# Pacing of the expert-weight ring loads on the sync queue in phase B

A Trainium2 kernel in raw Bass for eight cores, reviewed for correctness before it was run.

## The reference

~~~python
import numpy as np
import jax
import jax.numpy as jnp
def _softmax(x, axis=-1):
    return jax.nn.softmax(x, axis=axis)
def _gelu(x):
    return jax.nn.gelu(x, approximate=True)
def _silu(x):
    return jax.nn.silu(x)
def _sigmoid(x):
    return jax.nn.sigmoid(x)
def _layernorm(x, axis=-1, eps=1e-5):
    m = jnp.mean(x, axis=axis, keepdims=True)
    v = jnp.var(x, axis=axis, keepdims=True)
    return (x - m) / jnp.sqrt(v + eps)
def _scatter_add(tgt, idx, src, axis=0):
    return tgt.at[idx].add(src)
def _segment_sum(src, seg, n):
    return jax.ops.segment_sum(src, seg, n)
kernel_name = 'mk_seq_preln_d1_jaxref_1024_1d2050'
def setup_inputs(seed: int = 0):
    np.random.seed(seed)
    _w = jnp.asarray
    def _L0_attn_setup():
        import jax, jax.numpy as jnp
        import numpy as np
        import math
        from functools import partial
        N_HEAD = 16
        CHUNK = 64
        key = jax.random.key(seed)
        ks = jax.random.split(key, 5)
        B, T, D = (4, 4096, 1024)
        s = 0.02
        return {'x': jax.random.normal(ks[0], (B, T, D), jnp.float32), 'Wq': jax.random.normal(ks[1], (D, D), jnp.float32) * s, 'Wk': jax.random.normal(ks[2], (D, D), jnp.float32) * s, 'Wv': jax.random.normal(ks[3], (D, D), jnp.float32) * s, 'Wo': jax.random.normal(ks[4], (D, D), jnp.float32) * s, 'alpha_raw': jnp.zeros((1, N_HEAD, 1, 1), jnp.float32), 'beta_raw': jnp.zeros((1, N_HEAD, 1, 1), jnp.float32)}
    _L0_attn_in = _L0_attn_setup()
    def _L0_ffn_setup():
        import jax, jax.numpy as jnp
        import numpy as np
        DM, NE, ES, ESZ = (1024, 16, 4, 64)
        BATCH, SEQ = (8, 2048)
        key = jax.random.key(seed)
        k = jax.random.split(key, 5)
        scale = 0.02
        return {'x': jax.random.normal(k[0], (BATCH, SEQ, DM), dtype=jnp.float32), 'controller': jax.random.normal(k[1], (DM, NE, ES), dtype=jnp.float32) * scale, 'f1': jax.random.normal(k[2], (DM, NE, ES, ESZ), dtype=jnp.float32) * scale, 'f2': jax.random.normal(k[3], (NE, ES, ESZ, DM), dtype=jnp.float32) * scale, 'bias': jax.random.normal(k[4], (NE, ES, ESZ), dtype=jnp.float32) * scale}
    _L0_ffn_in = _L0_ffn_setup()
    _d = {
        "L0_attn_x": _L0_attn_in["x"],
        "L0_attn_Wq": _L0_attn_in["Wq"],
        "L0_attn_Wk": _L0_attn_in["Wk"],
        "L0_attn_Wv": _L0_attn_in["Wv"],
        "L0_attn_Wo": _L0_attn_in["Wo"],
        "L0_attn_alpha_raw": _L0_attn_in["alpha_raw"],
        "L0_attn_beta_raw": _L0_attn_in["beta_raw"],
        "L0_ffn_controller": _L0_ffn_in["controller"],
        "L0_ffn_f1": _L0_ffn_in["f1"],
        "L0_ffn_f2": _L0_ffn_in["f2"],
        "L0_ffn_bias": _L0_ffn_in["bias"],
    }
    _x0 = _d["L0_attn_x"]
    _d["L0_attn_x"] = jax.random.normal(jax.random.fold_in(jax.random.key(seed), 1), (16, 2048, 1024), dtype=_x0.dtype)
    del _x0
    return _d
def reference(L0_attn_x, L0_attn_Wq, L0_attn_Wk, L0_attn_Wv, L0_attn_Wo, L0_attn_alpha_raw, L0_attn_beta_raw, L0_ffn_controller, L0_ffn_f1, L0_ffn_f2, L0_ffn_bias):
    def _L0_attn_ref(x, Wq, Wk, Wv, Wo, alpha_raw, beta_raw):
        import jax, jax.numpy as jnp
        import numpy as np
        import math
        from functools import partial
        N_HEAD = 16
        CHUNK = 64
        B, T, D = x.shape
        H, C = (N_HEAD, CHUNK)
        DH = D // H
        N = T // C
        def proj(W):
            return (x @ W.T).reshape(B, T, H, DH).transpose(0, 2, 1, 3)
        q = proj(Wq)
        k = proj(Wk)
        v = proj(Wv)
        k = k / jnp.maximum(jnp.linalg.norm(k, axis=-1, keepdims=True), 1e-12)
        alpha = jax.nn.sigmoid(alpha_raw) * 0.5
        beta = jax.nn.sigmoid(beta_raw) * 2.0
        def chunks(a):
            return a.reshape(B, H, N, C, DH).transpose(2, 0, 1, 3, 4)
        qc_all, kc_all, vc_all = (chunks(q), chunks(k), chunks(v))
        mask = jnp.triu(jnp.ones((C, C), bool), 1)
        scale = 1.0 / math.sqrt(DH)
        def t_step(M, kv):
            k_t, v_t = kv
            Mk = jnp.einsum('bhde,bhe->bhd', M, k_t)
            forget = Mk[..., :, None] * k_t[..., None, :]
            write = v_t[..., :, None] * k_t[..., None, :]
            return (M - alpha * forget + beta * write, None)
        def chunk_step(M, qkv):
            qi, ki, vi = qkv
            scores = jnp.einsum('bhid,bhjd->bhij', qi, ki) * scale
            scores = jnp.where(mask, -jnp.inf, scores)
            attn = jax.nn.softmax(scores, axis=-1)
            attn_out = jnp.einsum('bhij,bhjd->bhid', attn, vi)
            mem_out = jnp.einsum('bhid,bhde->bhie', qi, M)
            chunk_out = attn_out + 0.1 * mem_out
            kv = (jnp.moveaxis(ki, 2, 0), jnp.moveaxis(vi, 2, 0))
            M, _ = jax.lax.scan(t_step, M, kv)
            return (M, chunk_out)
        M0 = jnp.zeros((B, H, DH, DH), x.dtype)
        _, outs = jax.lax.scan(chunk_step, M0, (qc_all, kc_all, vc_all))
        out = outs.transpose(1, 0, 3, 2, 4).reshape(B, T, D)
        return out @ Wo.T
    def _L0_ffn_ref(x, controller, f1, f2, bias):
        import jax, jax.numpy as jnp
        import numpy as np
        DM, NE, ES, ESZ = (1024, 16, 4, 64)
        BATCH, SEQ = (8, 2048)
        ne = controller.shape[1]
        d = x.shape[-1]
        grouped = x.reshape(x.shape[:-2] + (-1, ne, d))
        logits = jnp.einsum('...btd,des->...btes', grouped, controller)
        tie = jnp.linspace(0.0, 1e-06, ne, dtype=logits.dtype).reshape(ne, 1, 1)
        logits = logits + tie
        perm = (logits == jnp.max(logits, axis=-3, keepdims=True)).astype(x.dtype)
        sel = jnp.einsum('...btd,...btes->...besd', grouped, perm)
        inner = jax.nn.relu(jnp.einsum('...besd,desf->...besf', sel, f1) + bias)
        inter = jnp.einsum('...besf,esfd->...besd', inner, f2)
        out = jnp.einsum('...besd,...btes->...btd', inter, perm)
        return out.reshape(x.shape)
    x = L0_attn_x
    x = x + _L0_attn_ref(_layernorm(x, axis=-1), L0_attn_Wq, L0_attn_Wk, L0_attn_Wv, L0_attn_Wo, L0_attn_alpha_raw, L0_attn_beta_raw)
    x = x + _L0_ffn_ref(_layernorm(x, axis=-1), L0_ffn_controller, L0_ffn_f1, L0_ffn_f2, L0_ffn_bias)
    return x
~~~

## The kernel before

This version passed the check below.

Parts that the change does not touch are left out, as marked.

~~~python
import numpy as np
from contextlib import ExitStack
import concourse.bass as bass
import concourse.mybir as mybir
from concourse.bass_utils import run_bass_kernel_spmd
F32 = mybir.dt.float32
BF16 = mybir.dt.bfloat16
AF = mybir.ActivationFunctionType
ALU = mybir.AluOpType
AX = mybir.AxisListType.X
NCORE = 8
TC = 4096
D = 1024
NH = 16
NT = 32
NCONST = 16 * 14
PREP = 13
NY = 8
NR = 10
NPRE = 4
class Signal:
    def __init__(self, sem):
# ... lines 23 to 30 left out
def build_nc():
    nc = bass.Bass("TRN2", target_bir_lowering=False)
    ap = {}
    def din(name, shape):
        ap[name] = nc.dram_tensor(name, shape, F32, kind="ExternalInput").ap()
# ... lines 36 to 53 left out
    out_h = nc.dram_tensor("out", [TC, D], F32, kind="ExternalOutput").ap()
    x1_d = nc.dram_tensor("x1d", [TC, D], BF16, kind="Internal").ap()
    f1_d = nc.dram_tensor("f1d", [4096, D], BF16, kind="Internal").ap()
    f2_d = nc.dram_tensor("f2d", [4096, D], BF16, kind="Internal").ap()
    with ExitStack() as ctx:
        def sb(stack, name, shape, dt=BF16):
            return stack.enter_context(nc.sbuf_tensor(name, shape, dt))
        def ps(stack, name, shape, dt=F32):
            return stack.enter_context(nc.psum_tensor(name, shape, dt))
        def sem(name):
            return ctx.enter_context(nc.semaphore(name))
# ... lines 65 to 109 left out
def phase_a(nc, ctx, sb, ps, sem, env):
# ... lines 111 to 155 left out
    s_pw = sem("s_pw")
    s_w = sem("s_w")
    s_ph = sem("s_ph")
    s_h = sem("s_h")
# ... lines 160 to 175 left out
    with ExitStack() as pa:
# ... lines 177 to 204 left out
        A = [sb(pa, f"A{k}", [128, 1024]) for k in range(5)]
        AI = [sb(pa, f"AI{k}", [128, 1024]) for k in range(6)]
        B = [sb(pa, f"B{k}", [128, 1024]) for k in range(5)]
        W = [sb(pa, f"W{k}", [128, 1024]) for k in range(2)]
        Wf = sb(pa, "Wf", [128, 1024])
        RHS = sb(pa, "RHS", [128, 1024])
# ... lines 211 to 213 left out
        PT = [sb(pa, f"PT{b}", [128, 1024]) for b in range(2)]
# ... lines 215 to 427 left out
        def pe(t):
# ... lines 429 to 536 left out
            def factor(u, k):
                if 6 * u + k > 0:
                    t.wait_ge(s_w, 6 * u + k)
                t.wait_ge(s_ai, 6 * u + k + 1)
                for h in range(NH):
# ... lines 542 to 549 left out
            def state_h(e):
                t.wait_ge(s_w, 6 * e + 6)
                t.wait_ge(s_rhs, e + 1)
                t.wait_ge(s_o, e + 1)
# ... lines 554 to 698 left out
        def dve(v):
# ... lines 700 to 713 left out
                                ALU.subtract, ALU.mult).then_inc(s_xn, 1)
            def plus_eye(u, k):
                if k == 0:
                    v.wait_ge(s_mask, 2 * u + 1)
                else:
                    v.wait_ge(s_a, 4 * u + k)
                v.tensor_tensor(heads(AI[k][:, :]), heads(A[k][:, :]), by_mask(eye2), ALU.add).then_inc(s_ai, 1)
            def factor(u, k):
                v.wait_ge(s_pw, 6 * u + k + 1)
                v.tensor_copy((Wf if k == 5 else W[k % 2])[:], psW[:, 0:1024]).then_inc(s_w, 1)
            def x1_half(e, hf):
                if hf == 0:
                    if e > 1:
                        v.wait_ge(s_x1st[e % 2], 32 * (e // 2))
                v.wait_ge(s_pwo, 2 * e + hf + 1)
                v.tensor_add(x1_sb[e % 2][:, hf * 512:hf * 512 + 512], xbuf(e)[:, hf * 512:hf * 512 + 512],
                             (psD0, psD1)[hf][:, :]).then_inc(s_x1, 1)
            prep = Signal(s_prep)
            prep.on(v.memset(ones3[:], 1.0))
            prep.on(v.memset(cst[:, 0:1], 1e-5))
            stats(0)
            normal(0)
            prep.on(v.memset(onesblk[:], 0.0))
            prep.on(v.memset(H_sb[:], 0.0))
            prep.on(v.memset(M_sb[:], 0.0))
            zero = prep.on(v.memset(Ms_sb[:], 0.0))
            v.wait_ge(s_prep, zero)
            prep.on(v.memset(onesblk[0:64, 0:64], 1.0))
            prep.on(v.memset(onesblk[64:128, 64:128], 1.0))
            for i in range(-1, NT + 3):
                u, e = i - 2, i - 3
                proj = 0 <= i < NT
                solve = 0 <= u < NT
                ends = 0 <= e < NT
                if ends:
                    v.wait_ge(s_pa, 5 * e + 5)
                    v.tensor_tensor(heads(AI[5][:, :])[:, :, 0:32], heads(psX)[:, :, 0:32],
                                    eye2[:, 0:32].unsqueeze(1).broadcast_to([128, 16, 32]), ALU.add).then_inc(s_ai, 1)
                    factor(e, 3)
                    factor(e, 4)
                    factor(e, 5)
                if solve:
                    plus_eye(u, 0)
                    plus_eye(u, 1)
                if ends:
                    v.wait_ge(s_ph, e + 1)
                    v.tensor_add(H_sb[:], H_sb[:], psY).then_inc(s_h, 1)
                if proj:
                    v.wait_ge(s_sq, i + 1)
                    v.reduce_sum(kss[:, :].unsqueeze(2), heads(sq_sb[:, :]), axis=AX).then_inc(s_kss, 1)
                    v.wait_ge(s_kss, i + 1)
                    v.tensor_scalar_max(kss[:], kss[:], 1e-24).then_inc(s_kmax, 1)
                if solve:
                    plus_eye(u, 2)
                if ends:
                    v.wait_ge(s_pm, e + 1)
                    if e > 0:
                        v.wait_ge(s_ms, e)
                    v.tensor_add(M_sb[:], M_sb[:], psY).then_inc(s_m, 1)
                if i + 1 < NT:
                    v.wait_ge(s_tx, i + 2)
                    v.tensor_copy(xn_fm[(i + 1) % 2][:], psT).then_inc(s_xfm, 1)
                if solve:
                    v.wait_ge(s_pkh, u + 1)
                    v.tensor_add(RHS[:, :].rearrange("p (b a c) -> p b a c", b=2, a=8),
                                 v_tm[u % 3][:, :].rearrange("p (a b c) -> p b a c", a=8, b=2),
                                 psY.rearrange("p (b a c) -> p b a c", b=2, a=8)).then_inc(s_rhs, 1)
                if i + 2 < NT:
                    stats(i + 2)
                if solve:
                    plus_eye(u, 3)
                    factor(u, 0)
                if i + 2 < NT:
                    normal(i + 2)
                if proj:
                    v.wait_ge(s_tk, i + 1)
                    v.tensor_copy(k_fm[i % 3][:], psT).then_inc(s_kfm, 1)
                if solve:
                    factor(u, 1)
                if i == -1:
                    v.wait_ge(s_esig, 1)
                    plus = prep.on(v.tensor_scalar_add(ab_sb[:, :], ab_sb[:, :], 1.0))
                    v.wait_ge(s_prep, plus)
                    sig = prep.on(v.reciprocal(ab_sb[:, :], ab_sb[:, :]))
                    v.wait_ge(s_prep, sig)
                    prep.on(v.tensor_scalar_mul(nega[:], ab_sb[:, 0:8], -0.5))
                    prep.on(v.tensor_scalar_mul(b01[:], ab_sb[:, 8:16], 0.2))
                    v.wait_ge(s_const, NCONST)
                    prep.on(v.tensor_copy(heads(AI[5][:, :]), by_mask(eye2)))
                    assert prep.n == PREP
                if solve:
                    factor(u, 2)
                if proj:
                    v.wait_ge(s_tq, i + 1)
                    v.tensor_copy(q_fm[i % 3], psT1).then_inc(s_qfm, 1)
                if i == NT + 2:
                    choice_norm(v, env, 0)
                    choice_norm(v, env, 1)
                    choice_stats(v, env, 2)
                if ends:
                    x1_half(e, 0)
                if i == NT + 1:
                    choice_stats(v, env, 0)
                if i == NT + 2:
                    choice_stats(v, env, 3)
                if ends:
                    x1_half(e, 1)
                if solve:
                    plus_eye(u, 4)
                if i == NT + 1:
                    choice_stats(v, env, 1)
                if i == NT + 2:
                    choice_norm(v, env, 2)
                    choice_norm(v, env, 3)
        with nc.Block() as block:
            block.gpsimd(pool)
            block.sync(sync)
            block.scalar(act)
            block.tensor(pe)
            block.vector(dve)
def phase_b(nc, ctx, sb, ps, sem, env):
    x1_d, out_h = env["x1_d"], env["out_h"]
    f1_d, f2_d = env["f1_d"], env["f2_d"]
    ident_bf, ones3, y_sb = env["ident_bf"], env["ones3"], env["y_sb"]
    s_x, s_stat, s_ln, s_y = env["s_yx"], env["s_ystat"], env["s_yln"], env["s_y"]
    tie_sb, ctrl_sb, bias_sb, gmask_sb = env["tie_sb"], env["ctrl_sb"], env["bias_sb"], env["gmask_sb"]
    s_ty = sem("b_ty")
    s_yf = sem("b_yf")
    s_log = sem("b_log")
    s_max = sem("b_max")
    s_perm = sem("b_perm")
    s_tp = sem("b_tp")
    s_permT = sem("b_permT")
    s_psel = sem("b_psel")
    s_tps = sem("b_tps")
    s_pselT = sem("b_pselT")
    s_pg = sem("b_pg")
    s_ga = sem("b_ga")
    s_gv = sem("b_gv")
    s_w = [sem(f"b_w{r}") for r in range(NR)]
    s_pf1 = sem("b_pf1")
    s_relu = sem("b_relu")
    s_pf2 = sem("b_pf2")
    s_iv = sem("b_iv")
    s_ia = sem("b_ia")
    s_xs = [sem(f"b_xs{b}") for b in range(4)]
    s_pt = sem("b_pt")
    s_sv = sem("b_sv")
    s_sa = sem("b_sa")
    s_psc = sem("b_psc")
    s_outf = sem("b_outf")
    s_out = [sem(f"b_out{b}") for b in range(3)]
    with ExitStack() as pb:
        R = sb(pb, "R", [128, 65536])
        ring = sb(pb, "ring", [128, NR * 2048])
        pselT_sb = sb(pb, "pselT_sb", [128, 4096])
        yf_sb = [sb(pb, f"yf{b}", [128, 1024]) for b in range(2)]
        psel_sb = [sb(pb, f"psel{b}", [128, 256]) for b in range(3)]
        perm_sb = sb(pb, "perm_sb", [64, 128])
        permT_sb = sb(pb, "permT_sb", [128, 64])
        mx_sb = sb(pb, "mx_sb", [64, 8], F32)
        inner_sb = [sb(pb, f"inner{b}", [128, 128]) for b in range(2)]
        P = [ps(pb, f"P{b}", [128, 1024]) for b in range(4)]
        psYT = P[2][:, 0:512].bitcast(BF16)
        psL = P[2][0:64, 512:640]
        psPT = P[3][:, 512:1024].bitcast(BF16)[:, 0:64]
        psST = P[3][:, 0:512].bitcast(BF16)[:, 0:256]
        psF = [P[3][:, 0:128], P[3][:, 512:640]]
        rows_ps = [P[2][:, 0:512].bitcast(BF16), P[2][:, 512:1024].bitcast(BF16),
                   P[3][:, 0:512].bitcast(BF16), P[3][:, 512:1024].bitcast(BF16)]
        log3 = psL.rearrange("p (a b) -> p a b", b=16)
        xs_sb = [ring[:, 4096 + b * 1024:5120 + b * 1024] for b in range(4)]
        outf_sb = [ring[:, 8192 + b * 2048:10240 + b * 2048].bitcast(F32) for b in range(3)]
        rows_sb = [ring[:, 14336 + k * 1024:15360 + k * 1024] for k in range(4)]
        R_tile = R[:, :].rearrange("p (cb l h r) -> p cb l h r", cb=16, l=16, h=2)
        R_expert = R[:, :].rearrange("p (c b t e g) -> p c b t e g", c=8, b=2, t=32, e=32)
        def place(e):
            return R_expert[:, :, e // 32, :, e % 32, :]
        def half_tiles(ap):
            return ap.rearrange("p (c t g) -> p c t g", c=4, t=32)
        def gather_place(n, q):
            return R_tile[:, 4 * q:4 * q + 4, n % 16, :, :].rearrange("p cb h r -> p h cb r")
        def gathered_ps(q):
            return P[q % 2][:, 0:1024].rearrange("p (h cb r) -> p h cb r", h=2, cb=4)
        def w1(p):
            return ring[:, (p % NR) * 2048:(p % NR) * 2048 + 1024]
        def w2(p):
            return ring[:, (p % NR) * 2048 + 1024:(p % NR) * 2048 + 2048]
        def landed(m):
            p = m % 32
            return 32 * (m // 32 * ((31 - p % NR) // NR + 1) + p // NR + 1)
        def sync(y):
            def load_y(n):
                if n >= NY:
                    y.wait_ge(s_pg, 4 * (n - NY + 1))
                choice_load(y, env, n)
            def load_pair(m):
                p = m % 32
                if p >= NR:
                    y.wait_ge(s_pf2, 2 * (m - NR + 1))
                y.dma_start(out=w1(p), in_=f1_d[p * 128:p * 128 + 128, :]).then_inc(s_w[p % NR], 16)
                y.dma_start(out=w2(p), in_=f2_d[p * 128:p * 128 + 128, :]).then_inc(s_w[p % NR], 16)
            def load_xs(n):
                if n % 16 >= 4:
                    y.wait_ge(s_outf, n - 3)
                y.dma_start(out=xs_sb[n % 4], in_=x1_d[n * 128:n * 128 + 128, :]).then_inc(s_xs[n % 4], 16)
            def store(n):
                y.wait_ge(s_outf, n + 1)
                y.dma_start(out=out_h[n * 64:n * 64 + 64, :], in_=outf_sb[n % 3][0:64, :]).then_inc(s_out[n % 3], 16)
                y.dma_start(out=out_h[2048 + n * 64:2048 + n * 64 + 64, :],
                            in_=outf_sb[n % 3][64:128, :]).then_inc(s_out[n % 3], 16)
            for n in range(6, NY):
                load_y(n)
            for half in range(2):
                if half > 0:
                    for b in range(3):
                        y.wait_ge(s_out[b], 32 * ((15 - b) // 3 + 1))
                for k in range(NR):
                    load_pair(32 * half + k)
                    if NY + k < 16:
                        load_y(16 * half + NY + k)
                for p in range(NR, 32):
                    load_pair(32 * half + p)
                    if half == 0 and 16 <= p < 16 + NPRE:
                        load_y(p)
                y.wait_ge(s_pf2, 2 * (32 * half + 24))
                for tl in range(4):
                    load_xs(16 * half + tl)
                for tl in range(16):
                    store(16 * half + tl)
                    if tl + 4 < 16:
                        load_xs(16 * half + tl + 4)
                    if half == 0 and 2 <= tl < 2 + NY - NPRE:
                        load_y(16 + NPRE + tl - 2)
            for b in range(3):
                y.wait_ge(s_out[b], 32 * ((31 - b) // 3 + 1))
        def pool(g):
            def select(n):
                g.wait_ge(s_permT, n + 1)
                if n > 2:
                    g.wait_ge(s_pg, 4 * (n - 2))
                    g.wait_ge(s_tps, n - 2)
                g.tensor_tensor(psel_sb[n % 3][:, :].rearrange("p (e g) -> p e g", g=4),
                                permT_sb[:, :].unsqueeze(2).broadcast_to([128, 64, 4]),
                                gmask_sb[:, :].unsqueeze(1).broadcast_to([128, 64, 4]),
                                ALU.mult).then_inc(s_psel, 1)
            for half in range(2):
                for j in range(16):
                    select(16 * half + j)
        def act(s):
            def gathered(n, q):
                s.wait_ge(s_pg, 4 * n + q + 1)
                h = 1 if q == 3 else 2
                s.copy(gather_place(n, q)[:, 0:h, :, :], gathered_ps(q)[:, 0:h, :, :]).then_inc(s_ga, 1)
            def relu(m):
                s.wait_ge(s_pf1, m + 1)
                if m > 1:
                    s.wait_ge(s_pf2, 2 * (m - 1))
                s.activation(inner_sb[m % 2][:], psF[m % 2], AF.Relu,
                             bias=bias_sb[:, m % 32:m % 32 + 1]).then_inc(s_relu, 1)
            for half in range(2):
                for j in range(-2, 18):
                    n = 16 * half + j
                    if 0 <= j - 2:
                        gathered(n - 2, 0)
                        gathered(n - 2, 1)
                        gathered(n - 2, 2)
                    if NPRE <= j + 4 < 16:
                        choice_ln(s, env, n + 4)
                    if 0 <= j - 2:
                        gathered(n - 2, 3)
                relu(32 * half)
                for p in range(32):
                    m = 32 * half + p
                    if p + 1 < 32:
                        relu(m + 1)
                    for hf in range(2):
                        u = 2 * m + hf
                        s.wait_ge(s_pf2, u + 1)
                        s.copy(place(2 * p + 1)[:, 4 * hf:4 * hf + 4, :, :],
                               half_tiles(P[u % 3][:, 512:1024])).then_inc(s_ia, 1)
                    if half == 0 and 17 <= p < 17 + 3 * NPRE and p % 3 == 2:
                        choice_ln(s, env, 16 + (p - 17) // 3)
                for tl in range(16):
                    n = 16 * half + tl
                    for k in (1, 3):
                        s.wait_ge(s_pt, 4 * n + k + 1)
                        s.copy(rows_sb[k], rows_ps[k]).then_inc(s_sa, 1)
        def pe(t):
            def y_turn(n):
                t.wait_ge(s_y, n + 1)
                if n > 0:
                    t.wait_ge(s_yf, n)
                for c in range(8):
                    ins = t.transpose(psYT[:, c * 128:(c + 1) * 128], y_sb[n % NY][:, c * 128:(c + 1) * 128], ident_bf[:])
                ins.then_inc(s_ty, 1)
            def logits(n):
                t.wait_ge(s_yf, n + 1)
                if n > 0:
                    t.wait_ge(s_perm, n)
                for c in range(8):
                    t.matmul(psL, ctrl_sb[:, c * 64:(c + 1) * 64], yf_sb[n % 2][:, c * 128:(c + 1) * 128],
                             start=(c == 0), stop=False)
                t.matmul(psL, ones3[:], tie_sb[:], start=False, stop=True).then_inc(s_log, 1)
            def perm_turn(n):
                t.wait_ge(s_perm, n + 1)
                if n > 0:
                    t.wait_ge(s_permT, n)
                t.transpose(psPT, perm_sb[:], ident_bf[0:64, 0:64]).then_inc(s_tp, 1)
            def psel_turn(n):
                t.wait_ge(s_psel, n + 1)
                if n > 0:
                    t.wait_ge(s_pselT, n)
                for b in range(2):
                    ins = t.transpose(psST[:, b * 128:(b + 1) * 128], psel_sb[n % 3][:, b * 128:(b + 1) * 128],
                                      ident_bf[:])
                ins.then_inc(s_tps, 1)
            def gather(n, q):
                if 4 * n + q > 1:
                    t.wait_ge(s_ga, 4 * n + q - 1)
                if n > 0 and q == 1:
                    t.wait_ge(s_gv, n)
                for cc in range(2):
                    for h in range(2):
                        ins = t.matmul(P[q % 2][:, h * 512 + cc * 256:h * 512 + cc * 256 + 256],
                                       y_sb[n % NY][h * 64:h * 64 + 64, (2 * q + cc) * 128:(2 * q + cc) * 128 + 128],
                                       psel_sb[n % 3][h * 64:h * 64 + 64, :],
                                       start=True, stop=True, tile_position=(h * 64, 0))
                ins.then_inc(s_pg, 1)
            def layer1(m):
                t.wait_ge(s_w[m % 32 % NR], landed(m))
                if m > 1:
                    t.wait_ge(s_relu, m - 1)
                for c in range(8):
                    for j in range(2):
                        ins = t.matmul(psF[m % 2][j * 64:j * 64 + 64, :],
                                       w1(m % 32)[:, c * 128 + j * 64:c * 128 + j * 64 + 64],
                                       place(2 * (m % 32) + j)[:, c, :, :],
                                       start=(c == 0), stop=(c == 7), tile_position=(0, j * 64))
                ins.then_inc(s_pf1, 1)
            def layer2(m, hf):
                u = 2 * m + hf
                if hf == 0:
                    t.wait_ge(s_relu, m + 1)
                if u > 2:
                    t.wait_ge(s_iv, u - 2)
                    t.wait_ge(s_ia, u - 2)
                for c in range(4):
                    for j in range(2):
                        ins = t.matmul(P[u % 3][:, j * 512 + c * 128:j * 512 + c * 128 + 128],
                                       w2(m % 32)[j * 64:j * 64 + 64, (4 * hf + c) * 128:(4 * hf + c) * 128 + 128],
                                       inner_sb[m % 2][j * 64:j * 64 + 64, :],
                                       start=True, stop=True, tile_position=(j * 64, 0))
                ins.then_inc(s_pf2, 1)
            def rows(n, k):
                if n % 16 > 0:
                    if k % 2 == 0:
                        t.wait_ge(s_sv, 2 * (n - 1) + k // 2 + 1)
                    else:
                        t.wait_ge(s_sa, 2 * (n - 1) + k // 2 + 1)
                for c in range(8):
                    ins = t.transpose(rows_ps[k][:, c * 128:(c + 1) * 128],
                                      R_tile[:, 2 * c + k // 2, n % 16, k % 2, :], ident_bf[:])
                ins.then_inc(s_pt, 1)
            def scatter(n, b):
                t.wait_ge(s_sv, 2 * n + b + 1)
                t.wait_ge(s_sa, 2 * n + b + 1)
                if b == 0 and n > 1:
                    t.wait_ge(s_outf, n - 1)
                for f in range(2):
                    for h in range(2):
                        col = (n % 16) * 256 + b * 128 + h * 64
                        ins = t.matmul(P[n % 2][h * 64:h * 64 + 64, f * 512:f * 512 + 512], pselT_sb[:, col:col + 64],
                                       rows_sb[2 * b + h][:, f * 512:f * 512 + 512],
                                       start=(b == 0), stop=(b == 1), tile_position=(0, h * 64))
                if b == 1:
                    ins.then_inc(s_psc, 1)
            for half in range(2):
                if half > 0:
                    t.wait_ge(s_sv, 32 * half)
                    t.wait_ge(s_sa, 32 * half)
                for j in range(-2, 18):
                    n = 16 * half + j
                    if half > 0 and j == 2:
                        t.wait_ge(s_outf, 16 * half)
                    if 0 <= j - 2:
                        gather(n - 2, 0)
                    if j + 2 < 16:
                        y_turn(n + 2)
                    if 0 <= j - 2:
                        gather(n - 2, 1)
                    if 0 <= j + 1 < 16:
                        logits(n + 1)
                    if 0 <= j - 2:
                        gather(n - 2, 2)
                    if 0 <= j < 16:
                        perm_turn(n)
                    if 0 <= j - 1 < 16:
                        psel_turn(n - 1)
                    if 0 <= j - 2:
                        gather(n - 2, 3)
                t.wait_ge(s_ga, 4 * 16 * (half + 1))
# ... lines 1116 to 1207 left out
def _consts():
# ... lines 1209 to 1212 left out
    tie = np.tile(np.linspace(0.0, 1e-6, 16, dtype=np.float32), 8)
# ... lines 1214 to 1249 left out
~~~

## The change

Phase B streams 32 pairs of expert weight tiles per half through a ring of ten slots. The change keeps the sync queue from running far ahead. Once the ring has wrapped, a pair's `w1` load is issued only after the pair two back has landed, and its `w2` load only after the first load of the previous pair has landed. This bounds the weight DMAs in flight to a few, so other transfers share the DMA engines more evenly, and the arithmetic and buffer layout are untouched.

~~~diff
--- before.py
+++ after.py
@@ -910,9 +910,12 @@
             def load_pair(m):
                 p = m % 32
                 if p >= NR:
                     y.wait_ge(s_pf2, 2 * (m - NR + 1))
+                    y.wait_ge(s_w[(p - 2) % NR], landed(m - 2))
                 y.dma_start(out=w1(p), in_=f1_d[p * 128:p * 128 + 128, :]).then_inc(s_w[p % NR], 16)
+                if p >= NR:
+                    y.wait_ge(s_w[(p - 1) % NR], landed(m - 1) - 16)
                 y.dma_start(out=w2(p), in_=f2_d[p * 128:p * 128 + 128, :]).then_inc(s_w[p % NR], 16)
             def load_xs(n):
                 if n % 16 >= 4:
                     y.wait_ge(s_outf, n - 3)
~~~

## The check

The check is the build for the chip, then a run in the instruction-level simulator with its race detector on. The run must end, and the outputs must be finite and agree with the reference within bounds. The ways it can end:

A. it passes
B. a data race: two accesses to the same memory (SBUF, PSUM or DRAM) that nothing orders, a PSUM bank conflict among them
C. a semaphore race: a wait that different increments can meet, or an increment or clear that is not ordered with a wait and can change what the wait sees
D. deadlock or hang: instructions wait on each other for ever, whether the build finds the cycle, the simulator stops, or the run times out
E. NaN or inf turns up in an output or on the way
F. wrong values: finite, but they differ from the reference by more than the check allows
G. a read of memory that was never written or still holds another tile's data, or an access out of bounds
H. the build refuses the kernel: no space, an operand or instruction that the hardware rules do not allow, or a check of the builder such as low-precision accumulation
I. the chip stops the program with an error

## The review, before the run

The change adds two waits in `load_pair` on the sync engine. It adds no DMA, no increment and no buffer. The questions are whether the waits can always be met, whether their indices are right, and whether each names a definite event.

**Indices and totals.** Both waits run only for `p >= NR`, so `p - 2 >= 8` and `m - 1`, `m - 2` stay in the same half. The slot `(p - 2) % NR` therefore agrees with the one `landed(m - 2)` computes. Slots 0 and 1 take four pairs per half (0, 10, 20, 30) and slots 2 to 9 take three. `(31 - p % NR) // NR + 1` gives 4 and 3, so second-half targets are right. Safe.

**Deadlock.** Each wait is on DMAs the same engine issued earlier in program order. At m = 10 these are pairs 8 and 9, issued without the new waits. A DMA in flight needs nothing further from sync, so no cycle can form. PE still waits on full `landed(m)` values. Safe.

**Ring reuse.** `y.wait_ge(s_pf2, 2 * (m - NR + 1))` still precedes both writes to a slot. It proves both layer-2 halves of pair m-10 finished, so `w1(p)` and `w2(p)` have no remaining reader. The aliases `xs_sb`, `outf_sb` and `rows_sb` keep their guards. No memory ordering was removed.

**First new wait.** `y.wait_ge(s_w[(p - 2) % NR], landed(m - 2))` asks for the whole total. At m = 10 that is `s_w[8] >= 32`, which needs both DMAs of pair 8 in whichever order they finish. The next user of that slot is pair 18, which sync issues later. Only one set of increments can meet this wait. Safe.

**Second new wait: least trust.** `y.wait_ge(s_w[(p - 1) % NR], landed(m - 1) - 16)` is meant as "`w1` of the previous pair has landed". But `w1` and `w2` of one pair both do `.then_inc(s_w[p % NR], 16)` on the same semaphore.

- At m = 10 the target is `s_w[9] >= 16`. Pair 9 has p < NR, so its two loads are issued back to back and both are in flight. Either one's 16, or a mixture of their partial increments, meets the wait.
- At m = 11 the target is `s_w[0] >= 48`. Pair 0 settled 32 of it, and the other 16 can come from either load of pair 10. The wait between those two loads is on `s_w[9]`, so it does not order the completion of `w1(10)` before that of `w2(10)`.
- The pattern repeats for p = 10 to 31 in both halves, 44 waits in all.

Sharing one queue does not repair this. The Trainium skill's "DMA: Bandwidth & Descriptors" says completion is not FIFO per issuing engine. It also says an intermediate count, with two in-flight DMAs on one semaphore, does not tell which data landed.

Every other DMA wait visible here asks for a complete total, for example 32 per pair in `layer1`, 32 per store in `s_out`, `NCONST` for the constants. Buffers have their own semaphores. This is the first visible wait on half of a shared pair.

**Does it hurt data?** No. `w2(p)` is already free by `s_pf2`, and PE reads only after the full 32. Values, NaN, bounds and PSUM are unchanged. The fault can show only as an ambiguous semaphore wait in the race detector. It would be accepted only if the detector treats DMAs on one queue as completing in order.

**Other.** Shapes, dtypes, operands and space are unchanged, and `wait_ge` on sync is already used with such values. `load_y` calls interleaved in the first half at p = 16 to 19 can be delayed but are still issued.

Chances: A 0.27, B 0.02, C 0.66, D 0.02, E 0.005, F 0.01, G 0.005, H 0.005, I 0.005.

Forecast: C.

## The result

The version failed with a semaphore race.

~~~text
SemaphoreRace: SP (I-31151) waits for semaphore $200 b_w9 >= 16, which can be met by SP (I-31146) (incremented it to 16) and also by SP (I-31147) (incremented it to 32): on hardware the wait may pass after either.
~~~

## The repair

A later version passed the same check. Against the failing version:

~~~diff
--- before.py
+++ after.py
@@ -845,18 +845,19 @@
     s_tp = sem("b_tp")
     s_permT = sem("b_permT")
     s_psel = sem("b_psel")
     s_tps = sem("b_tps")
     s_pselT = sem("b_pselT")
     s_pg = sem("b_pg")
     s_ga = sem("b_ga")
     s_gv = sem("b_gv")
     s_w = [sem(f"b_w{r}") for r in range(NR)]
+    s_v = [sem(f"b_v{r}") for r in range(NR)]
     s_pf1 = sem("b_pf1")
     s_relu = sem("b_relu")
     s_pf2 = sem("b_pf2")
     s_iv = sem("b_iv")
     s_ia = sem("b_ia")
     s_xs = [sem(f"b_xs{b}") for b in range(4)]
     s_pt = sem("b_pt")
     s_sv = sem("b_sv")
     s_sa = sem("b_sa")
@@ -895,33 +896,33 @@
             return R_tile[:, 4 * q:4 * q + 4, n % 16, :, :].rearrange("p cb h r -> p h cb r")
         def gathered_ps(q):
             return P[q % 2][:, 0:1024].rearrange("p (h cb r) -> p h cb r", h=2, cb=4)
         def w1(p):
             return ring[:, (p % NR) * 2048:(p % NR) * 2048 + 1024]
         def w2(p):
             return ring[:, (p % NR) * 2048 + 1024:(p % NR) * 2048 + 2048]
         def landed(m):
             p = m % 32
-            return 32 * (m // 32 * ((31 - p % NR) // NR + 1) + p // NR + 1)
+            return 16 * (m // 32 * ((31 - p % NR) // NR + 1) + p // NR + 1)
         def sync(y):
             def load_y(n):
                 if n >= NY:
                     y.wait_ge(s_pg, 4 * (n - NY + 1))
                 choice_load(y, env, n)
             def load_pair(m):
                 p = m % 32
                 if p >= NR:
                     y.wait_ge(s_pf2, 2 * (m - NR + 1))
-                    y.wait_ge(s_w[(p - 2) % NR], landed(m - 2))
+                    y.wait_ge(s_v[(p - 2) % NR], landed(m - 2))
                 y.dma_start(out=w1(p), in_=f1_d[p * 128:p * 128 + 128, :]).then_inc(s_w[p % NR], 16)
                 if p >= NR:
-                    y.wait_ge(s_w[(p - 1) % NR], landed(m - 1) - 16)
-                y.dma_start(out=w2(p), in_=f2_d[p * 128:p * 128 + 128, :]).then_inc(s_w[p % NR], 16)
+                    y.wait_ge(s_w[(p - 1) % NR], landed(m - 1))
+                y.dma_start(out=w2(p), in_=f2_d[p * 128:p * 128 + 128, :]).then_inc(s_v[p % NR], 16)
             def load_xs(n):
                 if n % 16 >= 4:
                     y.wait_ge(s_outf, n - 3)
                 y.dma_start(out=xs_sb[n % 4], in_=x1_d[n * 128:n * 128 + 128, :]).then_inc(s_xs[n % 4], 16)
             def store(n):
                 y.wait_ge(s_outf, n + 1)
                 y.dma_start(out=out_h[n * 64:n * 64 + 64, :], in_=outf_sb[n % 3][0:64, :]).then_inc(s_out[n % 3], 16)
                 y.dma_start(out=out_h[2048 + n * 64:2048 + n * 64 + 64, :],
                             in_=outf_sb[n % 3][64:128, :]).then_inc(s_out[n % 3], 16)
@@ -1039,18 +1040,19 @@
                 for cc in range(2):
                     for h in range(2):
                         ins = t.matmul(P[q % 2][:, h * 512 + cc * 256:h * 512 + cc * 256 + 256],
                                        y_sb[n % NY][h * 64:h * 64 + 64, (2 * q + cc) * 128:(2 * q + cc) * 128 + 128],
                                        psel_sb[n % 3][h * 64:h * 64 + 64, :],
                                        start=True, stop=True, tile_position=(h * 64, 0))
                 ins.then_inc(s_pg, 1)
             def layer1(m):
                 t.wait_ge(s_w[m % 32 % NR], landed(m))
+                t.wait_ge(s_v[m % 32 % NR], landed(m))
                 if m > 1:
                     t.wait_ge(s_relu, m - 1)
                 for c in range(8):
                     for j in range(2):
                         ins = t.matmul(psF[m % 2][j * 64:j * 64 + 64, :],
                                        w1(m % 32)[:, c * 128 + j * 64:c * 128 + j * 64 + 64],
                                        place(2 * (m % 32) + j)[:, c, :, :],
                                        start=(c == 0), stop=(c == 7), tile_position=(0, j * 64))
                 ins.then_inc(s_pf1, 1)
~~~

## Which parts matter

Each of these was run through the same check:

- only the part of the repair at lines 854 to 854 (from `s_pf1 = sem("b_pf1")`) of the failing version: failed with a semaphore race, as before
- only the part of the repair at lines 904 to 904 (from `return 32 * (m // 32 * ((31 - p % NR) // NR + 1) + p // NR + 1)`) of the failing version: failed with a semaphore race, as before
- the repair without its part at lines 904 to 904 (from `return 32 * (m // 32 * ((31 - p % NR) // NR + 1) + p // NR + 1)`) of the failing version: deadlocked ("DeadlockException: Deadlock detected! / simulate(): machine quiescent with 5 timeline(s) still parked — deadlock: /   core 0 I-31044: parked on SemWait { wait: SyncWait { sync_type: semaphore, id: 184, ant_name: Some("b_permT"), wait_mode: sem_ge_imm, wait_value: Some(17), wait_reg: None }, receive_overhead_ns: 8 }")
- the repair without its part at lines 914 to 918 (from `y.wait_ge(s_w[(p - 2) % NR], landed(m - 2))`) of the failing version: deadlocked ("DeadlockException: Deadlock detected! / simulate(): machine quiescent with 5 timeline(s) still parked — deadlock: /   core 0 I-31044: parked on SemWait { wait: SyncWait { sync_type: semaphore, id: 184, ant_name: Some("b_permT"), wait_mode: sem_ge_imm, wait_value: Some(17), wait_reg: None }, receive_overhead_ns: 8 }")
- the repair without its part at lines 1048 to 1048 (from `if m > 1:`) of the failing version: failed with a data race ("RaceCondition: Single-core race (core 0) / READ(ring) without proper synchronization with prior op WRITE(ring) that updates b_v1 to 64, but this READ only waited on b_v1 >= 48. The prior op is SDMA packets on HWDGE queue of SP (qSPDynamicHW) engines 0,1,2,3,4,5,6,7,8,9,10,11,12,13,14,15 (#275 on engine 0). / Prior Instruction I-31265 :  SP DMACopy out=[dt.bfloat16@ring_set+3072:[[20480, 128], [1, 1024]]] in=[dt.bfloat16@f2d_set+4063232:[[1024, 128], [1, 1024]]] queue=qSPDynamicHW mode=Copy oob_is_err=True cce_op=AluOpType.bypass single_packet=False ant_d")

## Why

**The fault.** Two facts in `load_pair` collide. Both loads of a pair increment one semaphore: the `w1` line and the `w2` line each end in `.then_inc(s_w[p % NR], 16)`. The change then waits for half of that pair's total: `y.wait_ge(s_w[(p - 1) % NR], landed(m - 1) - 16)`.

**The arithmetic.** The tool names `b_w9 >= 16`. Slot 9 serves pairs 9, 19 and 29 of each half. The new wait asks for `landed(m - 1) - 16`. Pair 9 of the first half gives 32 * 1 - 16 = 16, pair 19 gives 48, pair 29 gives 80, and the second half starts at 112. So 16 belongs to m = 10, in front of the `w2(10)` load.

Sync has by then issued both loads of pair 9 with no wait between them, because `p >= NR` is false at p = 9. They are the only increments that bring `b_w9` to 16 and 32, so they are I-31146 and I-31147. Either load's 16, or a mixture of both, can satisfy a wait meant for `w1(9)`. That is the message.

The later half-total waits have the same shape. The run stopped at this one, so the others are known only from the code.

**The repair.** It gives `w2` its own semaphores `s_v`, leaving `s_w` to count `w1` alone. `landed` becomes 16 per pair, and the wait becomes `y.wait_ge(s_w[(p - 1) % NR], landed(m - 1))`. At m = 10 that is `s_w[9] >= 16`, and only `w1(9)` can supply it. The next increment of that semaphore is `w1(19)`, which sync issues later. This cures the ambiguity and keeps the pacing.

The curing lines are those at 914 to 918. The others keep the split consistent, and the part runs show it:

- Declaring `s_v` alone, or rescaling `landed` alone, still ends in a semaphore race.
- Without the rescaling it deadlocks. `layer1(0)` would wait for `s_w[0] >= 32` while pair 0 supplies 16. The next 16 comes from `w1(10)`, later in sync's code and behind `s_pf2 >= 2`, which needs `layer2(0)`. The one printed waiter, on `b_permT` for 17, matches Pool's `select(16)`, further downstream.
- Without lines 914 to 918 it deadlocks, since `layer1` waits on `s_v`, which nothing increments.
- Without the added wait in `layer1` it is a data race. The write is at ring offset 3072, slot 1's `w2`. Source offset 4063232 / 1024 = 3968 = 31 * 128, so it is pair 31. The count 64 is slot 1's fourth load, so it is the first half. PE had lost its wait for that load.

**Not settled.** No run keeps only the first new wait. Deleting the second new wait would also remove the ambiguity, at the cost of its pacing (not run). Why the last data race names pair 31 rather than an earlier pair is not shown.

## On a chip

The ambiguity is real on a chip: the Trainium skill's "DMA: Bandwidth & Descriptors" says an intermediate count shared by two in-flight DMAs does not show which data has landed. By the code, the harm here would be only looser pacing, because `s_pf2` already frees the slot and `layer1` waits for the pair's full `landed(m)` total before either tile is read. No chip run is shown.

## The review in hindsight

The review forecast C and named the wait and trip the tool reported. The deciding step was to compute the target at the first active trip, "At m = 10 the target is `s_w[9] >= 16`", and then to list who can supply it: "Pair 9 has p < NR, so its two loads are issued back to back and both are in flight."

It also separated this from the first new wait, which asks for a complete total and was not the wait reported. It argued that `s_pf2` and the full 32 in `layer1` protect the data. The tool did report a semaphore race and no data race.

The one doubt it left open was whether the checker treats DMAs on one queue as completing in order. The message answers that for this wait: it may pass after either load. No real flaw shows in the review.

## What to carry to other kernels

When a wait is added on a semaphore that several in-flight DMAs increment, compute the target on the first trip and list every increment that can reach it. A target below the complete total that different in-flight loads can meet names no particular load, even on one queue. If one load must be told from another while both are in flight, give each its own semaphore. Then rescale every target and put a wait ahead of every reader: leaving out the rescaling deadlocked this kernel, and leaving out the reader's wait caused a data race.
